# A change to a kernel

A Trainium2 kernel in raw Bass. Each change is traced through the code before it is run; then its result is given, and at the end why.

## The inputs

From the reference program:

~~~python
kernel_name = 'mk_prb_d1_jaxref_r8_7e4c6c'
~~~

The reference program's inputs, by name, type and shape:

~~~text
L0_attn_hidden_states: float32 [4, 1024, 128]
L0_attn_Wq: float32 [1024, 128]
L0_attn_Wk: float32 [1024, 128]
L0_attn_Wv: float32 [1024, 128]
L0_attn_Wa: float32 [16, 128]
L0_attn_ba: float32 [16]
L0_attn_Wb: float32 [16, 128]
L0_attn_bb: float32 [16]
L0_attn_conv_q_w: float32 [1024, 1, 4]
L0_attn_conv_q_b: float32 [1024]
L0_attn_conv_k_w: float32 [1024, 1, 4]
L0_attn_conv_k_b: float32 [1024]
L0_attn_conv_v_w: float32 [1024, 1, 4]
L0_attn_conv_v_b: float32 [1024]
L0_attn_Wg: float32 [1024, 128]
L0_attn_bg: float32 [1024]
L0_attn_Wo: float32 [128, 1024]
L0_ffn_gate_w: float32 [128, 8]
L0_ffn_gate_b: float32 [8]
L0_ffn_w1: float32 [8, 128, 512]
L0_ffn_b1: float32 [8, 512]
L0_ffn_w2: float32 [8, 512, 128]
L0_ffn_b2: float32 [8, 128]
~~~

## The kernel

This version passes the check below. Parts that the changes do not touch are left out, as marked.

~~~python
from contextlib import ExitStack
import concourse.bass as bass
from concourse import mybir
F32 = mybir.dt.float32
ALU = mybir.AluOpType
ACT = mybir.ActivationFunctionType
AX = mybir.AxisListType
B, T, D = 4, 1024, 128
H, DH = 16, 64
C = H * DH
TAPS = 4
E, FF = 8, 512
P = 128
S = B * T
# ... lines 15 to 17 left out
HP = C // P
# ... lines 19 to 23 left out
SAFE = 4.9
# ... lines 25 to 27 left out
CK = 64
NC = T // CK
NCH = B * NC
LAG = 7
LOG_LIMIT = 1500.0
class Tally:
    def __init__(self, sem, base=0, step=1):
        self.sem, self.base, self.step, self.n = sem, base, step, 0
    def on(self, ins):
        ins.then_inc(self.sem, self.step)
        self.n += self.step
        return self.n
    def wait(self, eng, n=None):
        eng.wait_ge(self.sem, self.base + (self.n if n is None else n))
def norm_and_route(nc, ctx, ps, PS, x, xT, res, route, ident, upto, la, log_beta, nb, bad, big, sems, dram):
    AROWS = 72
    with ExitStack() as c2:
        def sb(name, shape):
            return c2.enter_context(nc.sbuf_tensor(name, shape, F32))
        sem = lambda name: ctx.enter_context(nc.semaphore(name))
# ... lines 48 to 71 left out
        before = sb("before", [P, NT, E])
# ... lines 73 to 310 left out
def experts_and_project(nc, ctx, PS, ps, xT, nb, log_beta, n_now, c_now, res, route, ident, big, sems, dram):
# ... lines 312 to 317 left out
    with ExitStack() as c2:
        def sb(name, shape):
            return c2.enter_context(nc.sbuf_tensor(name, shape, F32))
        sem = lambda name: ctx.enter_context(nc.semaphore(name))
# ... lines 322 to 404 left out
        def _(pe):
            mm, turn = nc.tensor.matmul, nc.tensor.transpose
# ... lines 407 to 445 left out
            for u in range(ALL):
# ... lines 447 to 456 left out
                e, part = expert_part(u)
# ... lines 458 to 475 left out
        def _(act):
            act.wait_ge(taps_in, 6 * 16)
            act.wait_ge(b1_ps, 1)
            nc.scalar.activation(b1[:], ps[6][:, 0:E * KF], ACT.Copy).then_inc(b1_ready, 1)
            act.wait_ge(b1_ready, 1)
            def first_tap(u):
# ... lines 482 to 485 left out
                nc.scalar.activation(conv[:, u % NBUF, :], pair_of(u), ACT.Copy, scale=taps[:, hp, a, TAPS - 1:TAPS]).then_inc(tap_ready, 1)
# ... lines 487 to 515 left out
            for u in range(ALL + 2):
                if u < ALL:
                    first_tap(u)
                e, part = expert_part(u)
# ... lines 520 to 534 left out
        def _(dve):
# ... lines 536 to 542 left out
            def convolve(u):
                hp, a, b = step(u)
                dve.wait_ge(tap_ready, u + 1)
                for s in range(1, TAPS):
# ... lines 547 to 549 left out
                    d.scalar_tensor_tensor(out=out, in0=pair_of(u)[:, 0:T - s], scalar=taps[:, hp, a, TAPS - 1 - s:TAPS - s], in1=out,
                                           op0=ALU.mult, op1=ALU.add).then_inc(conv_ready if s == TAPS - 1 else conv_chain, 1)
# ... lines 552 to 564 left out
            def add_experts(n):
                dve.wait_ge(fetched[n // GT], 32 * GT)
                for i in range(2):
                    if i == 1:
                        dve.wait_ge(first_added, n + 1)
                    d.scalar_tensor_tensor(out=res[:, n, :], in0=back[:, i, n, :], scalar=route["share"][:, i, n:n + 1], in1=res[:, n, :],
                                           op0=ALU.mult, op1=ALU.add).then_inc(first_added if i == 0 else res_ready, 1)
            for u in range(ALL):
                convolve(u)
                e, part = expert_part(u)
# ... lines 575 to 592 left out
            for n in range(NT):
                add_experts(n)
            dve.wait_ge(n2_ready, 3)
def stream(nc, ctx, PS, ps, xT, ident, upto, la, nb, n_now, c_now, bad, unsafe, big, sems, dram, out):
# ... lines 597 to 628 stand in the diff
        row_in, row_out = sb("row_in", [P, 2, D]), sb("row_out", [P, 2, D])
        kmax, umax = sb("kmax", [P, NCH, HP]), sb("umax", [P, NCH, HP])
        mask_bf, ident_bf = sb("mask_bf", [P, HP, CK], BF16), sb("ident_bf", [P, P], BF16)
        bad_sum = sb("bad_sum", [P, 1])
        ones = sb("ones2", [P, P])
        head = [slice(0, CK), slice(CK, P)]
        top = [slice(0, W), slice(CK, CK + W)]
        low = [slice(W, CK), slice(CK + W, P)]
        wgo_in, setup, setup2, tri_ready = sems["wgo_in"], sem("setup"), sem("setup2"), sem("tri_ready")
        kq_in, v_here = [sem("kq_in%d" % i) for i in range(2)], [sem("v_in%d" % i) for i in range(2)]
        row_here, row_gone = [sem("row_in%d" % i) for i in range(2)], [sem("row_out%d" % i) for i in range(2)]
        (cum_ps, gb_ready, mask_ps, gam_ready, kgqg_ready, kq_ps, m_ready, p_ready, diag_ready, kt_ps, kd_ready, km_ready,
         vt_ps, nvc_ready, nv_ready, rows_ready, inv_chain, back_ready, x11_ready, d1_ps, gt_ready, d2_ps, x12_ready,
         z0_ps, r_ready, w_ps, w_ready, um_ready, s_ps, stg_ready, s_ready, y_ps, yc_ready, gate_ps, gate_ready, yg_ready,
         o_ps, o_ready) = [sem(n) for n in (
             "cum_ps gb_ready mask_ps gam_ready kgqg_ready kq_ps m_ready p_ready diag_ready kt_ps kd_ready km_ready "
# ... lines 645 to 650 stand in the diff
        bat = lambda g: g % B
        tok = lambda g: slice(bat(g) * T + tau(g) * CK, bat(g) * T + (tau(g) + 1) * CK)
        cols = lambda t, g: t[:, (bat(g) * NC + tau(g)) * HP:(bat(g) * NC + tau(g) + 1) * HP]
        col3 = lambda t, g: t[:, bat(g) * NC + tau(g), :]
        vec = lambda ap: ap.unsqueeze(2).broadcast_to([P, HP, CK])
        by_hp = lambda bank: ps[bank][:].rearrange("p (h t) -> p h t", h=HP)
        kq_pair = PS[:, 6:8, :].rearrange("p a (h i t) -> p (a h) i t", h=HP // 2, i=2)
        E_BANK, C_BANK, Z_BANK, S_BANK, Y_BANK, D_BANK = 0, 1, 2, 3, 4, 5
# ... lines 659 to 664 stand in the diff
                if f >= 2:
                    sp.wait_ge(kq_ps, f - 1)
                    sp.wait_ge(kt_ps, f - 1)
                    sp.wait_ge(kgqg_ready, f - 1)
                for i in range(2):
                    sp.dma_start(kq[:, f % 2, :, i, :], dram["qkv"][1 - i, :, tok(f)].rearrange("(h p) t -> p h t", p=P)).then_inc(kq_in[f % 2], 16)
            def load_v(c):
                if c >= 2:
                    sp.wait_ge(vt_ps, c - 1)
                sp.dma_start(v_in[:, c % 2, :, :], dram["qkv"][2, :, tok(c)].rearrange("(h p) t -> p h t", p=P)).then_inc(v_here[c % 2], 16)
            def rows(t, j, h):
                return t[tok(2 * j + h), :]
            def load_rows(j):
                if j >= 2:
                    sp.wait_ge(o_ready, j - 1)
                for h in range(2):
                    sp.dma_start(row_in[head[h], j % 2, :], rows(dram["res"], j, h)).then_inc(row_here[j % 2], 16)
            def store_rows(j):
                sp.wait_ge(o_ready, j + 1)
                for h in range(2):
                    sp.dma_start(rows(out.rearrange("b t d -> (b t) d"), j, h), row_out[head[h], j % 2, :]).then_inc(row_gone[j % 2], 16)
# ... lines 686 to 702 stand in the diff
        @block.tensor
        def _(pe):
            mm, turn = nc.tensor.matmul, nc.tensor.transpose
            pe.wait_ge(setup, 6)
            pe.wait_ge(wgo_in, 48)
            def cum(f):
                if f >= 1:
                    pe.wait_ge(gam_ready, f)
                for hp in range(HP):
                    for h in range(2):
                        k = (bat(f) * NC + tau(f)) * HP + hp
                        last = mm(ps[E_BANK][head[h], hp * CK:(hp + 1) * CK], la[head[h], k:k + 1].broadcast_to([CK, CK]), upto[head[h], head[h]],
                                  start=(hp == 0), stop=False, skip_group_check=True)
                last.then_inc(cum_ps, 1)
            def mask(f):
                pe.wait_ge(gb_ready, f + 1)
                mm(ps[E_BANK], ident_bf[:], mask_bf[:].rearrange("p h t -> p (h t)"), start=False, stop=True, skip_group_check=True).then_inc(mask_ps, 1)
            def keys_queries(f):
                pe.wait_ge(kq_in[f % 2], 32 * (f // 2 + 1))
                if f >= 1:
                    pe.wait_ge(p_ready, f)
                    pe.wait_ge(m_ready, f)
                for hp in range(HP):
                    for h in range(2):
# ... lines 727 to 760 stand in the diff
                    for h in range(2):
                        last = mm(d_ps[low[h], hp, :], mt[top[h], tau(c) % 2, bat(c), hp, W:CK], x11[top[h], bat(c) * HP + hp, :],
                                  start=True, stop=True)
# ... lines 764 to 771 stand in the diff
                                  start=True, stop=True)
                last.then_inc(d2_ps, 1)
            def chain_z0(c):
# ... lines 775 to 789 stand in the diff
                    for h in range(2):
                        last = mm(ps[Z_BANK][head[h], hp * CK:(hp + 1) * CK], xt[head[h], bat(c), hp, :], r[head[h], c % 2, hp, :],
                                  start=True, stop=True)
                last.then_inc(w_ps, 1)
            def chain_s(c):
                pe.wait_ge(w_ready, c + 1)
# ... lines 796 to 805 stand in the diff
                pe.wait_ge(p_ready, c + 1)
                if c >= 1:
                    pe.wait_ge(yc_ready, c)
                for hp in range(HP):
                    for h in range(2):
                        o = ps[Y_BANK][head[h], hp * CK:(hp + 1) * CK]
# ... lines 812 to 818 stand in the diff
                if c >= 1:
                    pe.wait_ge(yc_ready, c)
                    pe.wait_ge(s_ready, c)
                for j in range(4):
                    if j >= 2:
                        pe.wait_ge(gate_ready, 4 * t + j - 1)
                    for i in range(2):
                        hp = 2 * j + i
                        last = mm(ps[(Y_BANK, S_BANK)[j % 2]][:, i * B * CK:(i + 1) * B * CK], wg[:, hp * P:(hp + 1) * P],
                                  xT[:].rearrange("p (b t) -> p b t", b=B)[:, :, t * CK:(t + 1) * CK], start=True, stop=True)
                    last.then_inc(gate_ps, 1)
            def outputs(j):
                pe.wait_ge(yg_ready, 2 * j + 2)
                pe.wait_ge(x12_ready, min(2 * j + 3, NCH))
                if j >= 1:
                    pe.wait_ge(o_ready, j)
                for hp in range(HP):
# ... lines 836 to 867 stand in the diff
            last.then_inc(tail_ps, 1)
            for b in range(B):
                last = turn(ps[1][:, b * P:(b + 1) * P], la[:, b * P:(b + 1) * P], ident[:])
            last.then_inc(tail_ps, 1)
            pe.wait_ge(tail, 2)
            ends = gb[:].rearrange("p a h t -> p (a h t)")
            for i in range(2):
                last = turn(ps[2][0:8, i * P:(i + 1) * P], ends[:, i * 8:(i + 1) * 8], ident[:])
            last.then_inc(tail_ps, 1)
            pe.wait_ge(tail, 3)
            turn(ps[3][:, 0:8], ends[0:8, 256:256 + P], ident[0:8, 0:8]).then_inc(tail_ps, 1)
            pe.wait_ge(tail, 4)
            mm(ps[4][:, 0:1], ones[:], bad_sum[:], start=True, stop=True).then_inc(tail_ps, 1)
        @block.scalar
        def _(act):
            fn = nc.scalar.activation
            act.wait_ge(wgo_in, 48)
            def decays(f):
                act.wait_ge(cum_ps, f + 1)
                if f >= 2:
                    act.wait_ge(kgqg_ready, f - 1)
                fn(gb[:, f % 2, :, :], by_hp(E_BANK), ACT.Exp).then_inc(gb_ready, 1)
            def pair_decays(f):
                act.wait_ge(mask_ps, f + 1)
                if f >= 2:
                    act.wait_ge(p_ready, f - 1)
                    act.wait_ge(kd_ready, f - 1)
                for hp in range(HP):
                    last = fn(gam[:, f % 2, hp, :], ps[E_BANK][:, hp * CK:(hp + 1) * CK], ACT.Exp, bias=cols(nb, f)[:, hp:hp + 1])
                last.then_inc(gam_ready, 1)
            def values(c):
                act.wait_ge(vt_ps, c + 1)
                if c >= 2:
                    act.wait_ge(r_ready, c - 1)
                fn(nv[:, c % 2, :, :], by_hp(C_BANK), ACT.Copy).then_inc(nvc_ready, 1)
            def halves1(c):
                act.wait_ge(d1_ps, c + 1)
                if c >= 2:
                    act.wait_ge(d2_ps, c - 1)
                for h in range(2):
                    last = fn(gt[low[h], c % 2, :, :], d_ps[low[h], :, :], ACT.Copy)
                last.then_inc(gt_ready, 1)
            def halves2(c):
                act.wait_ge(d2_ps, c + 1)
                for h in range(2):
                    last = fn(xt[top[h], bat(c), :, W:CK], d_ps[top[h], :, :], ACT.Copy)
                last.then_inc(x12_ready, 1)
            def blocks11(t):
                act.wait_ge(back_ready, t + 1)
                for h in range(2):
                    x = xt[top[h], :, :, :].rearrange("p b h t -> p (b h) t")
                    last = fn(x[:, :, 0:W], x[:, :, W:CK], ACT.Copy)
                last.then_inc(x11_ready, 1)
            def diagonals(f):
                act.wait_ge(m_ready, f + 1)
                for h in range(2):
                    m = mt[low[h], tau(f) % 2, bat(f), :, :]
                    last = fn(m[:, :, 0:W], m[:, :, W:CK], ACT.Copy)
# ... lines 926 to 982 stand in the diff
        def _(pool):
            g = nc.gpsimd
            g.memset(ident_bf[:], 0.0).then_inc(setup2, 1)
            g.memset(prod[:, 0:P], 0.0).then_inc(setup2, 1)
            g.memset(ones[:], 1.0).then_inc(setup, 1)
            g.memset(st[:], 0.0).then_inc(setup, 1)
            g.memset(xt[:], 0.0).then_inc(setup, 1)
            g.memset(rows_x[:], 0.0).then_inc(setup2, 1)
            pool.wait_ge(setup2, 3)
            g.affine_select(out=ident_bf[:], in_=ident_bf[:], compare_op=ALU.not_equal, fill=1.0, base=0,
# ... lines 993 to 1036 stand in the diff
            dve.wait_ge(tri_ready, 1)
            for h in range(2):
# ... lines 1039 to 1070 stand in the diff
                if c >= 2:
                    dve.wait_ge(w_ps, c - 1)
                d.tensor_tensor(r[:, c % 2, :, :], nv[:, c % 2, :, :], by_hp(Z_BANK), ALU.subtract).then_inc(r_ready, 1)
            def scores(f):
                dve.wait_ge(kq_ps, f + 1)
                dve.wait_ge(gam_ready, f + 1)
                if f >= 2 * B:
                    dve.wait_ge(d1_ps, f - 2 * B + 1)
                d.scalar_tensor_tensor(out=mt[:, tau(f) % 2, bat(f), :, :], in0=kq_pair[:, :, 0, :], scalar=-1.0, in1=gam[:, f % 2, :, :],
                                       op0=ALU.mult, op1=ALU.mult).then_inc(m_ready, 1)
                if f >= RING:
# ... lines 1082 to 1125 stand in the diff
            long = lambda t: t[:].rearrange("p a h t -> p (a h t)")
            steps.on(d.tensor_tensor(flat(umax), flat(umax), flat(kmax), ALU.mult))
            steps.wait(dve)
            dve.wait_ge(kd_ready, NCH)
            dve.wait_ge(p_ready, NCH)
            d.tensor_tensor(long(gam)[:, 0:512], flat(umax), c_now[:], ALU.mult).then_inc(tail, 1)
            dve.wait_ge(tail_ps, 1)
            seg = lambda ap: ap.rearrange("p (a t) -> p a t", t=CK)
            push, moved = seg(long(r)[:, 0:512]), seg(long(r)[:, 512:1024])
            keep, keep_next = seg(long(nv)[:, 0:512]), seg(long(nv)[:, 512:1024])
            dve.wait_ge(w_ps, NCH)
            steps.on(d.tensor_copy(push, seg(ps[0][:])))
            dve.wait_ge(tail_in, 1)
            steps.wait(dve)
            back = 1
            while back < CK:
# ... lines 1142 to 1144 left out
                steps.wait(dve)
                steps.on(d.tensor_tensor(push[:, :, back:], push[:, :, back:], moved[:, :, back:], ALU.add))
                steps.wait(dve)
# ... lines 1148 to 1155 left out
            steps.wait(dve)
            piece = lambda start, t: ends[0:8, start + t * HP:start + (t + 1) * HP]
            for t in range(NC - 1):
                steps.on(d.tensor_tensor(piece(256, t + 1), piece(512 + P, t), piece(256, t), ALU.mult))
                steps.wait(dve)
                ins = d.tensor_tensor(piece(256, t + 1), piece(256, t + 1), piece(512, t), ALU.add)
                if t == NC - 2:
                    ins.then_inc(tail, 1)
                else:
                    steps.on(ins)
                    steps.wait(dve)
            dve.wait_ge(tail_ps, 4)
            steps.on(d.tensor_copy(ends[:, 24:32], ps[3][:, 0:8]))
            steps.wait(dve)
            steps.on(d.tensor_tensor(moved, keep, ends[:, 24:32].unsqueeze(2).broadcast_to([P, 8, CK]), ALU.mult))
# ... lines 1171 to 1177 stand in the diff
            dve.wait_ge(tail_ps, 5)
            good = P * 2 * 512
            d.tensor_scalar(unsafe[:], ps[4][:, 0:1], float(good) - 0.5, None, ALU.is_lt).then_inc(tail, 1)
            dve.wait_ge(tail, 5)
def replay(nc, ctx, dram, tag=""):
    HALF = DH // 2
    TB = 32
    NB = T // TB
    G = B * H
    with ExitStack() as c2:
        def sb(name, shape):
            return c2.enter_context(nc.sbuf_tensor(name + tag, shape, F32))
        sem = lambda name: ctx.enter_context(nc.semaphore(name + tag))
# ... lines 1191 to 1198 left out
        prod = sb("prod", [P, HALF, DH])
# ... lines 1200 to 1202 left out
        ab_in, norm_sq, norm_root = sem("ab_all_in"), sem("norm_sq"), sem("norm_root")
        blk_in = [sem(f"blk_in{i}") for i in range(2)]
        y_out = [sem(f"y_out{i}") for i in range(2)]
        y_ready, chain_s, state_ready, qprod_ready = sem("y_ready"), sem("step_chain"), sem("state_ready"), sem("qprod_ready")
# ... lines 1207 to 1231 left out
        def _(pool):
            with nc.gpsimd.Fori(0, NB // 2) as it:
                for t in range(2 * TB):
                    par, tt = divmod(t, TB)
                    pool.wait_ge(state_ready, it * (2 * TB) + t + 1)
                    nc.gpsimd.tensor_tensor(qprod[:, t % 2, :, :], state[:],
                                            qk[:, par, 0, :, tt:tt + 1].rearrange("p j o -> p o j").broadcast_to([P, HALF, DH]),
                                            ALU.mult).then_inc(qprod_ready, 1)
        @block.scalar
        def _(act):
# ... lines 1242 to 1251 left out
            for par in range(2):
                act.wait_ge(y_out[par], NB // 2 * 2 * B * 16 + 16)
        @block.vector
        def _(dve):
            PER = 2 * (7 + 5 * TB)
            dve.wait_ge(ab_in, 4 * B * 16)
# ... lines 1258 to 1261 left out
            with nc.vector.Fori(0, NB // 2) as it:
                chain = Tally(chain_s, base=it * PER + 1)
                for par in range(2):
# ... lines 1265 to 1273 left out
                    nc.vector.tensor_reduce(norm[:], sq[:].rearrange("p j t -> p t j"), AX.X, ALU.add).then_inc(norm_sq, 1)
# ... lines 1275 to 1281 left out
                    dve.wait_ge(y_out[par], it * (2 * B * 16) + 16)
# ... lines 1283 to 1305 left out
                    nc.vector.tensor_reduce(y[:, par, :, TB - 1], qprod[:, (TB - 1) % 2, :, :], AX.X, ALU.add).then_inc(y_ready, 1)
                assert chain.n == PER, (chain.n, PER)
def gate_and_output(nc, ctx, ps, xT, dram, out):
    with ExitStack() as c2:
        def sb(name, shape):
            return c2.enter_context(nc.sbuf_tensor(name, shape, F32))
        sem = lambda name: ctx.enter_context(nc.semaphore(name))
# ... lines 1313 to 1317 left out
        gate = sb("gate_all", [P, 2, HP, 512])
        w_in, g_ps, g_ready = sem("wgo_in_all"), sem("g_ps"), sem("g_ready")
        y_in = [sem(f"y_in{i}") for i in range(2)]
        gated, o_ps, o_ready, o_out = sem("gated"), sem("o_ps"), sem("o_ready"), sem("o_out")
# ... lines 1322 to 1384 left out
def build(nc, x, dram, out):
    with ExitStack() as ctx:
        I32 = mybir.dt.int32
        PS = ctx.enter_context(nc.psum_tensor("PS", [P, 8, 512], F32))
        ps = [PS[:, i, :] for i in range(8)]
        sb = lambda name, shape, dt=F32: ctx.enter_context(nc.sbuf_tensor(name, shape, dt))
        xT = sb("xT", [P, S])
        ident, upto = sb("ident", [P, P]), sb("upto", [P, P])
        la, nb, n_now, c_now = [sb(n, [P, NCH * HP]) for n in ("log_decay", "neg_cum", "k_norm", "c_now")]
        bad, unsafe = sb("bad", [P, 2]), sb("unsafe", [P, 1], I32)
        for name in ("moe_in", "moe_out"):
            dram[name] = nc.dram_tensor(name, (ROWS, D), F32, kind="Internal").ap()
        dram["res"] = nc.dram_tensor("res_scratch", (S, D), F32, kind="Internal").ap()
        big = {"wg": sb("wg", [P, C]), "wo": sb("wo", [P, HP, D]), "bg": sb("bg", [P, HP])}
        sems = {n: ctx.enter_context(nc.semaphore(n)) for n in ("taps_in", "moe_w_in", "wgo_in")}
        sems["w_in"] = [ctx.enter_context(nc.semaphore(f"w_in{a}")) for a in range(3)]
# ... lines 1401 to 1415 left out
def kernel(**inputs):
# ... lines 1417 to 1429 left out
    for name, a in laid.items():
        a = np.ascontiguousarray(a)
        arrays["in_" + name] = a
        dram[name] = nc.dram_tensor("in_" + name, a.shape, mybir.dt.from_np(a.dtype), kind="ExternalInput").ap()
    out = nc.dram_tensor("out_0", (B, T, D), F32, kind="ExternalOutput").ap()
    dram["ab"] = nc.dram_tensor("ab_scratch", (2 * H, S), F32, kind="Internal").ap()
    dram["qkv"] = nc.dram_tensor("qkv_scratch", (3, C, S), F32, kind="Internal").ap()
    dram["yT"] = nc.dram_tensor("y_scratch", (C, S), F32, kind="Internal").ap()
    dram["diag"] = nc.dram_tensor("diag_scratch", (4, 8 * 4, 32 * 32), F32, kind="Internal").ap()
    dram["inverse"] = nc.dram_tensor("inverse_scratch", (4, 8, 2, 4, 32 * 32), F32, kind="Internal").ap()
# ... lines 1440 to 1442 left out
~~~

## The check

Each version is built for the chip and then run in the instruction-level simulator with its race detector on. The run must end, and the outputs must be finite and agree with the reference within bounds. A version can fail by a data race, a semaphore race, a deadlock, NaN or inf, wrong values, a read of memory that it has not written, or a refusal by the build. The simulator fills memory that was never written with NaN and refuses most reads of bytes that still belong to an earlier tile.

## Change 1, to the kernel above

~~~diff
--- before.py
+++ after.py
@@ -597,32 +597,39 @@
     W = 32
     BF16 = mybir.dt.bfloat16
     NP = NCH // 2
-    SLOTS = NCH + LAG + 2
+    SLOTS = NCH + LAG + 3
+    LATE = LAG + 1
     with ExitStack() as c2:
         def sb(name, shape, dt=F32):
             return c2.enter_context(nc.sbuf_tensor(name, shape, dt))
         sem = lambda name: ctx.enter_context(nc.semaphore("s_" + name))
-        RING = 8
+        RING, RING_KD, RING_KG = 9, 8, 8
+        HALF = W // 2
+        SKEW = HALF * W + HALF
+        QUAD = HALF // 4
+        INV = 2 * (HALF - 1) + 1 + 16
         kq = sb("kq", [P, 2, HP, 2, CK])
         v_in = sb("v_in", [P, 2, HP, CK])
         gb = sb("gb", [P, 2, HP, CK])
         g_end = sb("g_end", [P, RING, HP])
         gam = sb("gam", [P, 2, HP, CK])
         mt = sb("mt", [P, 2, B, HP, CK])
-        kg, qg = sb("kg", [P, LAG, HP, CK]), sb("qg", [P, RING, HP, CK])
-        pT, kd = sb("pT", [P, RING, HP, CK]), sb("kd", [P, RING, HP, CK])
+        kg, qg = sb("kg", [P, RING_KG, HP, CK]), sb("qg", [P, RING, HP, CK])
+        pT, kd = sb("pT", [P, RING, HP, CK]), sb("kd", [P, RING_KD, HP, CK])
         nv = sb("nv", [P, 2, HP, CK])
         xt = sb("xt", [P, B, HP, CK])
         x11 = sb("x11", [P, B * HP, W])
-        rows_m = sb("rows_m", [P, W, W])
-        rows_x = sb("rows_x", [P, W, W])
+        rows_m = sb("rows_m", [P, 2 * SKEW])
+        rows_x = sb("rows_x", [P, 2 * SKEW])
+        x22 = sb("x22", [P, HALF, HALF])
+        half_way = sb("half_way", [P, HALF, HALF])
         prod = sb("prod", [P, W * W])
         gt = sb("gt", [P, 2, HP, W])
         r = sb("r", [P, 2, HP, CK])
-        w = sb("w", [P, 2, HP, CK])
+        w = sb("w", [P, HP, CK])
         st = sb("st", [P, B, HP, CK])
-        st_g = sb("st_g", [P, 2, HP, CK])
-        yc = sb("yc", [P, 2, HP, CK])
+        st_g = sb("st_g", [P, HP, CK])
+        yc = sb("yc", [P, HP, CK])
         gate = sb("gate", [P, HP, B, CK])
         yg = sb("yg", [P, 2, HP, CK])
         wg, wo, bg = big["wg"], big["wo"], big["bg"]
@@ -645,6 +652,7 @@
              "vt_ps nvc_ready nv_ready rows_ready inv_chain back_ready x11_ready d1_ps gt_ready d2_ps x12_ready "
              "z0_ps r_ready w_ps w_ready um_ready s_ps stg_ready s_ready y_ps yc_ready gate_ps gate_ready yg_ready "
              "o_ps o_ready").split()]
+        kt_copied = sem("kt_copied")
         tail, tail_ps, tail_in = sem("tail"), sem("tail_ps"), sem("tail_in")
         block = c2.enter_context(nc.Block())
         tau = lambda g: g // B
@@ -659,6 +667,8 @@
         d_ps = ps[D_BANK][:, 0:HP * W].rearrange("p (h t) -> p h t", h=HP)
         o_bank = ps[D_BANK][:, HP * W:HP * W + D]
         ok = lambda g: 0 <= g < NCH
+        square = lambda t: t[:, 0:W * W].rearrange("p (s r) -> p s r", s=W)
+        twin = lambda t: t[:].rearrange("p (k z) -> p k z", k=2)[:, :, 0:HALF * W].rearrange("p k (s r) -> p k s r", r=W)
         @block.sync
         def _(sp):
             def load_kq(f):
@@ -686,17 +696,18 @@
             load_kq(0)
             load_kq(1)
             load_v(0)
-            for i in range(SLOTS + 1):
-                c = i - LAG
+            load_v(1)
+            for i in range(SLOTS):
+                c, z = i - LATE, i - LAG
                 if i >= 1 and ok(i + 1):
                     load_kq(i + 1)
-                if c + 2 >= 1 and ok(c + 2):
-                    load_v(c + 2)
+                if z >= 0 and ok(z + 2):
+                    load_v(z + 2)
                 if c % 2 == 0 and ok(c):
                     load_rows(c // 2)
                 if c % 2 == 1 and ok(c - 3):
                     store_rows((c - 3) // 2)
-            for j in range((SLOTS - LAG - 3) // 2 + 1, NP):
+            for j in range((SLOTS - 1 - LATE - 3) // 2 + 1, NP):
                 store_rows(j)
             for i in range(2):
                 sp.wait_ge(row_gone[i], NP // 2 * 32)
@@ -727,34 +738,35 @@
                         last = mm(ps[6 + hp // 4][head[h], hp % 4 * P:(hp % 4 + 1) * P], kq[head[h], f % 2, hp, 0, :],
                                   kq[head[h], f % 2, hp, :, :].rearrange("p i t -> p (i t)"), start=True, stop=True)
                 last.then_inc(kq_ps, 1)
-            def turn_keys(f, c):
-                if ok(c + 1):
-                    pe.wait_ge(nvc_ready, c + 2)
+            def turn_keys(f, z):
+                if ok(z + 1):
+                    pe.wait_ge(nvc_ready, z + 2)
                 elif f >= 1:
-                    pe.wait_ge(kd_ready, f)
+                    pe.wait_ge(kt_copied, f)
                     pe.wait_ge(km_ready, f)
                 for hp in range(HP):
                     for h in range(2):
                         last = mm(ps[C_BANK][head[h], hp * CK:(hp + 1) * CK], kq[head[h], f % 2, hp, 0, :], ident[head[h], head[h]],
                                   start=True, stop=True)
                 last.then_inc(kt_ps, 1)
-            def turn_values(c, f):
-                pe.wait_ge(v_here[c % 2], 16 * (c // 2 + 1))
+            def turn_values(z, f):
+                pe.wait_ge(v_here[z % 2], 16 * (z // 2 + 1))
                 done = min(f, NCH)
                 if done >= 1:
-                    pe.wait_ge(kd_ready, done)
+                    pe.wait_ge(kt_copied, done)
                     pe.wait_ge(km_ready, done)
-                if c >= 1:
-                    pe.wait_ge(nvc_ready, c)
+                if z >= 1:
+                    pe.wait_ge(nvc_ready, z)
                 for hp in range(HP):
                     for h in range(2):
-                        last = mm(ps[C_BANK][head[h], hp * CK:(hp + 1) * CK], v_in[head[h], c % 2, hp, :], ident[head[h], head[h]],
+                        last = mm(ps[C_BANK][head[h], hp * CK:(hp + 1) * CK], v_in[head[h], z % 2, hp, :], ident[head[h], head[h]],
                                   start=True, stop=True)
                 last.then_inc(vt_ps, 1)
             def double1(c):
                 pe.wait_ge(back_ready, tau(c) + 1)
                 if c >= 1:
                     pe.wait_ge(gt_ready, c)
+                    pe.wait_ge(x12_ready, c)
                 if c >= 3:
                     pe.wait_ge(o_ready, (c - 1) // 2)
                 for hp in range(HP):
@@ -764,8 +776,6 @@
                 last.then_inc(d1_ps, 1)
             def double2(c):
                 pe.wait_ge(gt_ready, c + 1)
-                if c >= 1:
-                    pe.wait_ge(x12_ready, c)
                 for hp in range(HP):
                     for h in range(2):
                         last = mm(d_ps[top[h], hp, :], gt[low[h], c % 2, hp, :], xt[low[h], bat(c), hp, W:CK],
@@ -775,15 +785,15 @@
                 if c >= B:
                     pe.wait_ge(s_ready, c - B + 1)
                 pe.wait_ge(kgqg_ready, c + 1)
-                if c >= 1:
-                    pe.wait_ge(w_ready, c)
+                if c >= 2:
+                    pe.wait_ge(w_ready, c - 1)
                 for hp in range(HP):
                     for h in range(2):
-                        last = mm(ps[Z_BANK][head[h], hp * CK:(hp + 1) * CK], kg[head[h], c % LAG, hp, :], st[head[h], bat(c), hp, :],
+                        last = mm(ps[Z_BANK][head[h], hp * CK:(hp + 1) * CK], kg[head[h], c % RING_KG, hp, :], st[head[h], bat(c), hp, :],
                                   start=True, stop=True)
                 last.then_inc(z0_ps, 1)
             def chain_w(c):
-                pe.wait_ge(r_ready, c + 1)
+                pe.wait_ge(r_ready, min(c + 2, NCH))
                 pe.wait_ge(x12_ready, c + 1)
                 pe.wait_ge(x11_ready, tau(c) + 1)
                 for hp in range(HP):
@@ -796,10 +806,11 @@
                 pe.wait_ge(kd_ready, c + 1)
                 if c >= 1:
                     pe.wait_ge(s_ready, c)
-                pe.wait_ge(gate_ready, 4 * (tau(c) + 1))
+                if bat(c) == 1:
+                    pe.wait_ge(gate_ready, 4 * (tau(c) + 1))
                 for hp in range(HP):
                     for h in range(2):
-                        last = mm(ps[S_BANK][head[h], hp * CK:(hp + 1) * CK], kd[head[h], c % RING, hp, :], w[head[h], c % 2, hp, :],
+                        last = mm(ps[S_BANK][head[h], hp * CK:(hp + 1) * CK], kd[head[h], c % RING_KD, hp, :], w[head[h], hp, :],
                                   start=True, stop=True)
                 last.then_inc(s_ps, 1)
             def chain_y(c):
@@ -812,7 +823,7 @@
                         mm(o, st[head[h], bat(c), hp, :], qg[head[h], c % RING, hp, :], start=True, stop=False, skip_group_check=True)
                     for h in range(2):
                         o = ps[Y_BANK][head[h], hp * CK:(hp + 1) * CK]
-                        last = mm(o, w[head[h], c % 2, hp, :], pT[head[h], c % RING, hp, :], start=False, stop=True, skip_group_check=True)
+                        last = mm(o, w[head[h], hp, :], pT[head[h], c % RING, hp, :], start=False, stop=True, skip_group_check=True)
                 last.then_inc(y_ps, 1)
             def gates(c):
                 t = tau(c)
@@ -836,32 +847,33 @@
                     for h in range(2):
                         last = mm(o_bank[head[h], :], yg[:, h, hp, :], wo[:, hp, :], start=(hp == 0), stop=(hp == HP - 1), skip_group_check=True)
                 last.then_inc(o_ps, 1)
-            for i in range(SLOTS):
-                f, c = i, i - LAG
+            for i in range(-1, SLOTS):
+                f, z, c = i, i - LAG, i - LATE
+                if ok(z):
+                    chain_z0(z)
+                if ok(f + 1):
+                    cum(f + 1)
                 if ok(c):
                     double1(c)
-                    chain_z0(c)
-                if ok(f):
-                    cum(f)
-                if ok(c) and bat(c) == 0:
-                    gates(c)
-                if ok(c + 1):
-                    turn_values(c + 1, f)
                 if ok(f):
                     keys_queries(f)
                 if ok(c):
                     double2(c)
-                if ok(f):
-                    mask(f)
+                if ok(f + 1):
+                    mask(f + 1)
+                if ok(z + 1):
+                    turn_values(z + 1, f)
                 if ok(c):
                     chain_w(c)
-                if ok(f):
-                    turn_keys(f, c)
+                if ok(c) and bat(c) == 1:
+                    gates(c)
                 if c % 2 == 0 and ok(c - 2):
                     outputs((c - 2) // 2)
                 if ok(c):
                     chain_s(c)
                     chain_y(c)
+                if ok(f):
+                    turn_keys(f, z)
             pe.wait_ge(tail, 1)
             for b in range(B):
                 last = turn(ps[0][:, b * P:(b + 1) * P], gam[:].rearrange("p a h t -> p (a h t)")[:, b * P:(b + 1) * P], ident[:])
@@ -926,57 +938,54 @@
                 last.then_inc(diag_ready, 1)
             def updates(c):
                 act.wait_ge(w_ps, c + 1)
-                if c >= 2:
-                    act.wait_ge(y_ps, c - 1)
-                    act.wait_ge(um_ready, c - 1)
-                fn(w[:, c % 2, :, :], by_hp(Z_BANK), ACT.Copy).then_inc(w_ready, 1)
-            def end_keys(f):
+                if c >= 1:
+                    act.wait_ge(y_ps, c)
+                    act.wait_ge(um_ready, c)
+                fn(w[:], by_hp(Z_BANK), ACT.Copy).then_inc(w_ready, 1)
+            def copy_keys(f):
                 act.wait_ge(kt_ps, f + 1)
-                act.wait_ge(gam_ready, f + 1)
-                if f >= RING:
-                    act.wait_ge(s_ps, f - RING + 1)
-                for hp in range(HP):
-                    last = fn(kd[:, f % RING, hp, :], ps[C_BANK][:, hp * CK:(hp + 1) * CK], ACT.Copy, scale=gam[:, f % 2, hp, CK - 1:CK])
-                last.then_inc(kd_ready, 1)
+                if f >= RING_KD:
+                    act.wait_ge(s_ps, f - RING_KD + 1)
+                fn(kd[:, f % RING_KD, :, :], by_hp(C_BANK), ACT.Copy).then_inc(kt_copied, 1)
             def results(c):
                 act.wait_ge(y_ps, c + 1)
-                if c >= 2:
-                    act.wait_ge(yg_ready, c - 1)
-                fn(yc[:, c % 2, :, :], by_hp(Y_BANK), ACT.Copy).then_inc(yc_ready, 1)
+                if c >= 1:
+                    act.wait_ge(yg_ready, c)
+                fn(yc[:], by_hp(Y_BANK), ACT.Copy).then_inc(yc_ready, 1)
             def gates(c):
                 t = tau(c)
                 for j in range(4):
                     act.wait_ge(gate_ps, 4 * t + j + 1)
-                    if j == 0 and c >= 1:
-                        act.wait_ge(yg_ready, c)
+                    if j == 0 and t >= 1:
+                        act.wait_ge(yg_ready, B * t)
                     for i in range(2):
                         hp = 2 * j + i
                         last = fn(gate[:, hp, :, :], ps[(Y_BANK, S_BANK)[j % 2]][:, i * B * CK:(i + 1) * B * CK].rearrange("p (b t) -> p b t", b=B),
                                   ACT.Silu, bias=bg[:, hp:hp + 1])
                     last.then_inc(gate_ready, 1)
-            for i in range(SLOTS):
-                f, c = i, i - LAG
-                if ok(c) and bat(c) == 0:
-                    blocks11(tau(c))
+            for i in range(-1, SLOTS):
+                f, z, c = i, i - LAG, i - LATE
+                if ok(f + 1):
+                    decays(f + 1)
                 if ok(c):
                     halves1(c)
-                if ok(f):
-                    decays(f)
-                if ok(c) and bat(c) == 0:
-                    gates(c)
-                if ok(c + 1):
-                    values(c + 1)
-                if ok(c):
+                    if bat(c) == 0:
+                        blocks11(tau(c))
                     halves2(c)
-                if ok(f):
-                    pair_decays(f)
+                if ok(f + 1):
+                    pair_decays(f + 1)
                 if ok(c):
                     updates(c)
+                if ok(z + 1):
+                    values(z + 1)
+                if ok(c) and bat(c) == 1:
+                    gates(c)
                 if ok(f):
-                    end_keys(f)
                     diagonals(f)
                 if ok(c):
                     results(c)
+                if ok(f):
+                    copy_keys(f)
             act.wait_ge(tail_ps, 2)
             fn(nv[:].rearrange("p a h t -> p (a h t)")[:, 0:512], ps[1][:], ACT.Exp).then_inc(tail_in, 1)
         @block.gpsimd
@@ -993,44 +1002,52 @@
                             pattern=[[-1, P]], channel_multiplier=1).then_inc(setup, 1)
             g.affine_select(out=prod[:, 0:P], in_=prod[:, 0:P], compare_op=ALU.is_ge, fill=-1e30, base=0,
                             pattern=[[1, P]], channel_multiplier=-1).then_inc(tri_ready, 1)
-            g.memset(rows_x[:].rearrange("p s t -> p (s t)")[:, 0:W * W:W + 1], 1.0).then_inc(setup2, 1)
+            g.memset(rows_x[:, 0:W * W:W + 1], 1.0).then_inc(setup2, 1)
             def decayed(f):
                 pool.wait_ge(gb_ready, f + 1)
                 pool.wait_ge(kq_in[f % 2], 32 * (f // 2 + 1))
-                if f >= LAG:
-                    pool.wait_ge(z0_ps, f - LAG + 1)
+                if f >= RING_KG:
+                    pool.wait_ge(z0_ps, f - RING_KG + 1)
                 if f >= RING:
                     pool.wait_ge(y_ps, f - RING + 1)
                     pool.wait_ge(stg_ready, f - RING + 1)
-                g.tensor_tensor(kg[:, f % LAG, :, :], kq[:, f % 2, :, 0, :], gb[:, f % 2, :, :], ALU.mult)
+                g.tensor_tensor(kg[:, f % RING_KG, :, :], kq[:, f % 2, :, 0, :], gb[:, f % 2, :, :], ALU.mult)
                 g.tensor_copy(g_end[:, f % RING, :], gb[:, f % 2, :, CK - 1])
                 g.tensor_tensor(qg[:, f % RING, :, :], kq[:, f % 2, :, 1, :], gb[:, f % 2, :, :], ALU.mult).then_inc(kgqg_ready, 1)
+            def end_keys(f):
+                pool.wait_ge(kt_copied, f + 1)
+                pool.wait_ge(gam_ready, f + 1)
+                g.tensor_tensor(kd[:, f % RING_KD, :, :], kd[:, f % RING_KD, :, :], vec(gam[:, f % 2, :, CK - 1]), ALU.mult).then_inc(kd_ready, 1)
             def values(c):
                 pool.wait_ge(nvc_ready, c + 1)
                 g.tensor_tensor(nv[:, c % 2, :, :], nv[:, c % 2, :, :], vec(cols(n_now, c)), ALU.mult).then_inc(nv_ready, 1)
             def old_state(c):
                 if c >= B:
                     pool.wait_ge(s_ready, c - B + 1)
-                if c >= 2:
-                    pool.wait_ge(s_ready, c - 1)
+                if c >= 1:
+                    pool.wait_ge(s_ready, c)
                 pool.wait_ge(kgqg_ready, c + 1)
-                g.tensor_tensor(st_g[:, c % 2, :, :], st[:, bat(c), :, :], vec(g_end[:, c % RING, :]), ALU.mult).then_inc(stg_ready, 1)
+                g.tensor_tensor(st_g[:], st[:, bat(c), :, :], vec(g_end[:, c % RING, :]), ALU.mult).then_inc(stg_ready, 1)
             def gated(c):
                 pool.wait_ge(yc_ready, c + 1)
                 pool.wait_ge(gate_ready, 4 * (tau(c) + 1))
                 if c >= 2:
                     pool.wait_ge(o_ps, (c - 2) // 2 + 1)
-                g.tensor_tensor(yg[:, c % 2, :, :], yc[:, c % 2, :, :], gate[:, :, bat(c), :], ALU.mult).then_inc(yg_ready, 1)
-            for i in range(SLOTS):
-                f, c = i, i - LAG
-                if ok(c - 1):
+                g.tensor_tensor(yg[:, c % 2, :, :], yc[:], gate[:, :, bat(c), :], ALU.mult).then_inc(yg_ready, 1)
+            for i in range(-1, SLOTS):
+                f, z, c = i, i - LAG, i - LATE
+                if ok(f):
+                    decayed(f)
+                if ok(f - 1):
+                    end_keys(f - 1)
+                if ok(c - 1) and bat(c - 1):
                     gated(c - 1)
                 if ok(c):
                     old_state(c)
-                if ok(f):
-                    decayed(f)
-                if ok(c + 1):
-                    values(c + 1)
+                if ok(z + 1):
+                    values(z + 1)
+                if ok(c - 1) and bat(c - 1) == 0:
+                    gated(c - 1)
         @block.vector
         def _(dve):
             d = nc.vector
@@ -1039,32 +1056,52 @@
                 d.tensor_copy(mask_bf[head[h], :, :], prod[head[h], head[h]].unsqueeze(1).broadcast_to([CK, HP, CK])).then_inc(setup, 1)
             dve.wait_ge(setup, 6)
             dve.wait_ge(setup2, 4)
-            def invert(t, lo, hi):
+            def load_blocks(t):
+                dve.wait_ge(diag_ready, B * (t + 1))
+                if t >= 1:
+                    dve.wait_ge(back_ready, t)
+                d.transpose(square(rows_m), mt[:, t % 2, :, :, 0:W].rearrange("p b h t -> p t (b h)")).then_inc(rows_ready, 1)
+            def product(i, shape, in0, in1, sums):
+                n = shape[0] * shape[1] * shape[2]
+                p = prod[:, 0:n].rearrange("p (a b r) -> p a b r", a=shape[0], b=shape[1])
+                if i:
+                    dve.wait_ge(inv_chain, i)
+                d.tensor_tensor(p, in0, in1, ALU.mult).then_inc(inv_chain, 1)
+                dve.wait_ge(inv_chain, i + 1)
+                d.tensor_reduce(sums, p, AX.X, ALU.add).then_inc(inv_chain, 1)
+            def invert_rows(t, lo, hi):
                 if lo == 1:
-                    dve.wait_ge(diag_ready, B * (t + 1))
-                    if t >= 1:
-                        dve.wait_ge(back_ready, t)
-                    d.transpose(rows_m[:],
-                                mt[:, t % 2, :, :, 0:W].rearrange("p b h t -> p t (b h)")).then_inc(rows_ready, 1)
                     dve.wait_ge(rows_ready, t + 1)
-                base = t * 2 * (W - 1)
                 for n in range(lo, hi):
-                    i = base + 2 * (n - 1)
-                    p = prod[:, 0:n * n].rearrange("p (s r) -> p s r", s=n)
-                    if i:
-                        dve.wait_ge(inv_chain, i)
-                    d.tensor_tensor(p, rows_x[:, 0:n, 0:n], rows_m[:, n:n + 1, 0:n].broadcast_to([P, n, n]), ALU.mult).then_inc(inv_chain, 1)
-                    dve.wait_ge(inv_chain, i + 1)
-                    d.tensor_reduce(rows_x[:, 0:n, n], p, AX.X, ALU.add).then_inc(inv_chain, 1)
+                    product(t * INV + 2 * (n - 1), (2, n, n), twin(rows_x)[:, :, 0:n, 0:n],
+                            twin(rows_m)[:, :, n:n + 1, 0:n].broadcast_to([P, 2, n, n]), twin(rows_x)[:, :, 0:n, n])
+            def turn_x22(t):
+                i = t * INV + 2 * (HALF - 1)
+                dve.wait_ge(inv_chain, i)
+                d.tensor_copy(x22[:], square(rows_x)[:, HALF:W, HALF:W].rearrange("p u t -> p t u")).then_inc(inv_chain, 1)
+            def left_products(t, lo, hi):
+                for k in range(lo, hi):
+                    s0 = k * QUAD
+                    shape = (QUAD, HALF, HALF - s0)
+                    product(t * INV + 2 * (HALF - 1) + 1 + 2 * k, shape,
+                            square(rows_m)[:, HALF:W, s0:HALF].unsqueeze(1).broadcast_to([P, *shape]),
+                            square(rows_x)[:, s0:s0 + QUAD, s0:HALF].unsqueeze(2).broadcast_to([P, *shape]), half_way[:, s0:s0 + QUAD, :])
+            def right_products(t, lo, hi):
+                for k in range(lo, hi):
+                    t0 = k * QUAD
+                    shape = (HALF, QUAD, t0 + QUAD)
+                    product(t * INV + 2 * (HALF - 1) + 1 + 8 + 2 * k, shape,
+                            x22[:, t0:t0 + QUAD, 0:t0 + QUAD].unsqueeze(1).broadcast_to([P, *shape]),
+                            half_way[:, :, 0:t0 + QUAD].unsqueeze(2).broadcast_to([P, *shape]),
+                            square(rows_x)[:, 0:HALF, HALF + t0:HALF + t0 + QUAD])
             def give_back(t):
-                dve.wait_ge(inv_chain, (t + 1) * 2 * (W - 1))
+                dve.wait_ge(inv_chain, (t + 1) * INV)
                 if t >= 1:
                     dve.wait_ge(d1_ps, B * t)
-                if t >= 1:
                     dve.wait_ge(w_ps, B * t)
-                d.transpose(x11[:].rearrange("p m s -> p s m"), rows_x[:])
+                d.transpose(x11[:].rearrange("p m s -> p s m"), square(rows_x))
                 d.transpose(xt[:, :, :, W:CK].rearrange("p b h t -> p t (b h)"),
-                            rows_x[:].rearrange("p s t -> p t s")).then_inc(back_ready, 1)
+                            square(rows_x).rearrange("p s t -> p t s")).then_inc(back_ready, 1)
             def residual(c):
                 dve.wait_ge(z0_ps, c + 1)
                 dve.wait_ge(nv_ready, c + 1)
@@ -1082,44 +1119,65 @@
                     dve.wait_ge(y_ps, f - RING + 1)
                 d.tensor_tensor(pT[:, f % RING, :, :], kq_pair[:, :, 1, :], gam[:, f % 2, :, :], ALU.mult).then_inc(p_ready, 1)
             def key_peaks(f):
-                dve.wait_ge(kd_ready, f + 1)
+                dve.wait_ge(kt_copied, f + 1)
                 d.tensor_reduce(col3(kmax, f), by_hp(C_BANK), AX.X, ALU.max, apply_absolute_value=True).then_inc(km_ready, 1)
             def update_peaks(c):
                 dve.wait_ge(w_ready, c + 1)
-                d.tensor_reduce(col3(umax, c), w[:, c % 2, :, :], AX.X, ALU.max, apply_absolute_value=True).then_inc(um_ready, 1)
+                d.tensor_reduce(col3(umax, c), w[:], AX.X, ALU.max, apply_absolute_value=True).then_inc(um_ready, 1)
             def new_state(c):
                 dve.wait_ge(s_ps, c + 1)
                 dve.wait_ge(stg_ready, c + 1)
                 dve.wait_ge(y_ps, c + 1)
-                d.tensor_tensor(st[:, bat(c), :, :], st_g[:, c % 2, :, :], by_hp(S_BANK), ALU.add).then_inc(s_ready, 1)
+                d.tensor_tensor(st[:, bat(c), :, :], st_g[:], by_hp(S_BANK), ALU.add).then_inc(s_ready, 1)
             def finish(j):
                 dve.wait_ge(o_ps, j + 1)
                 dve.wait_ge(row_here[j % 2], 32 * (j // 2 + 1))
                 if j >= 2:
                     dve.wait_ge(row_gone[j % 2], 32 * (j // 2))
                 d.tensor_tensor(row_out[:, j % 2, :], row_in[:, j % 2, :], o_bank, ALU.add).then_inc(o_ready, 1)
-            CUT = (1, 22, 28, W)
-            for i in range(SLOTS):
-                f, c = i, i - LAG
-                third = i % B
-                t = tau(i) - 1
-                if ok(c):
-                    residual(c)
-                if third < 3 and 0 <= t < NC:
-                    invert(t, CUT[third], CUT[third + 1])
+            for i in range(-1, SLOTS):
+                f, z, c = i, i - LAG, i - LATE
+                part = f % B
+                t = f // B - 1
+                inverse = 0 <= t < NC
+                if ok(c - 1):
+                    new_state(c - 1)
+                if ok(f - 1):
+                    key_peaks(f - 1)
+                if ok(z):
+                    residual(z)
+                if inverse and part == 0:
+                    load_blocks(t)
+                    invert_rows(t, 1, 5)
+                elif inverse and part == 1:
+                    invert_rows(t, 11, 13)
+                elif inverse and part == 2:
+                    left_products(t, 1, 2)
+                elif inverse and part == 3:
+                    right_products(t, 2, 3)
                 if ok(f):
                     scores(f)
+                if inverse and part == 0:
+                    invert_rows(t, 5, 8)
+                elif inverse and part == 1:
+                    invert_rows(t, 13, 16)
+                elif inverse and part == 2:
+                    left_products(t, 2, 4)
+                elif inverse and part == 3:
+                    right_products(t, 3, 4)
+                    give_back(t)
                 if ok(c):
                     update_peaks(c)
-                if third == 2 and 0 <= t < NC:
-                    give_back(t)
-                if ok(f):
-                    key_peaks(f)
                 if c % 2 == 0 and ok(c - 2):
                     finish((c - 2) // 2)
-                if ok(c):
-                    new_state(c)
-            steps = Tally(inv_chain, base=NC * 2 * (W - 1))
+                if inverse and part == 0:
+                    invert_rows(t, 8, 11)
+                elif inverse and part == 1:
+                    turn_x22(t)
+                    left_products(t, 0, 1)
+                elif inverse and part == 2:
+                    right_products(t, 0, 2)
+            steps = Tally(inv_chain, base=NC * INV)
             dve.wait_ge(um_ready, NCH)
             dve.wait_ge(km_ready, NCH)
             flat = lambda t: t[:].rearrange("p n h -> p (n h)")
@@ -1171,7 +1229,7 @@
             steps.wait(dve)
             steps.on(d.tensor_tensor(push, push, moved, ALU.add))
             steps.wait(dve)
-            steps.on(d.tensor_scalar(long(yc)[:, 0:512], long(r)[:, 0:512], SAFE, None, ALU.is_le, ALU.add,
+            steps.on(d.tensor_scalar(yc[:].rearrange("p h t -> p (h t)"), long(r)[:, 0:512], SAFE, None, ALU.is_le, ALU.add,
                                      accum_out=bad[:, 1:2]))
             steps.wait(dve)
             d.tensor_reduce(bad_sum[:], bad[:], AX.X, ALU.add).then_inc(tail, 1)
~~~

### Trace

1. Hunks in order.
- Constants and buffers: SLOTS 74, LATE 8, RING 9, RING_KD 8, RING_KG 8, INV 47. `w`, `st_g`, `yc` become single. `x22`, `half_way` are new, and `rows_m`/`rows_x` are flat 1056.
- New semaphore `kt_copied`, views `square`, `twin`.
- SP: `load_v(1)` early, loads keyed on z, store tail.
- PE helpers: waits for banks C (1), Z (2), S (3), D (5); PE loop from -1.
- ACT: single-buffer waits, `copy_keys`, gates at bat 1, new order.
- Pool: `end_keys` scales `kd` in place, `gated` is split.
- DVE: blocked inverse, later `give_back`, `new_state`/`key_peaks` one slot later, Tally base, `yc` tail view.

2. Space. Outer bytes per partition: xT 16384, ident+upto 1024, four decay tables 8192, bad+unsafe 12, wg+wo 8192, bg 32: 33836.
Stream: kq 8192, v_in 4096, gb 4096, g_end 288, gam 4096, mt 16384, kg 16384, qg 18432, pT 18432, kd 16384, nv 4096, xt 8192, x11 4096, rows 8448, x22+half_way 2048, prod 4096, gt 2048, r 4096, w 2048, st 8192, st_g 2048, yc 2048, gate 8192, yg 4096, row_in+row_out 2048, peaks 4096, mask_bf 1024, ident_bf 256, bad_sum 4, ones 512: 178468.
Total 212304. The Trainium skill's SBUF page leaves about 208 KiB after the descriptor scratch, here about 212,800. That leaves about 500 bytes, enough for padding of the three tiny tiles. Lines 1401-1415 are left out, so an unseen outer tile cannot be excluded. Growth is 2336 bytes.

3. Does `twin` address the second diagonal block? SKEW = 528 = 16*32+16, so k=1 starts at square[16,16]. With n at most 15 the columns never wrap. Highest read of `rows_m` is 528+15*32+14 = 1022, below the 1024 written by `load_blocks`. `rows_x` is memset whole, then ones go at step 33.

4. Chain counts. Rows n=1..15 run as 1-5, 5-8, 8-11, 11-13, 13-16: 30 increments. `turn_x22` waits t*47+30 and makes 31. Left k=0 (part 1), 1, then 2-3 (part 2) start at 31, 33, 35, 37; right k=0-1 (part 2), 2, 3 (part 3) at 39, 41, 43, 45. End 47 = INV. Tail base is 16*47 = 752, consistent. Each product waits for all earlier links, closing RAW on `prod`, `x22`, `half_way` and `rows_x`.

5. Arithmetic. rows_x[s,n] is L(n,s). `half_way[s,u]` = sum over r from s0 of m(16+u,r)*rows_x[s,r]; entries r<s are memset zeros, so starting at s0 loses nothing. `x22[t,u]` = L22(t,u), zero above its diagonal. The right product yields the sum over u up to t0+3 for rows_x[s,16+t]. That is L22*m21*L11, the correct block. Prod sizes: 4*16*16 = 1024 and 16*4*16 = 1024 fit; output shapes match (QUAD,HALF) and (HALF,QUAD). Operands have three free dimensions, within `s3s3d3_tt`.

6. `give_back(t)` at i=4t+7. It needs `d1_ps` 4t and `w_ps` 4t, i.e. chain_w(4t-1), c=4t-1, the same slot. Cycle? chain_w waits r_ready min(c+2, NCH)=4t+1, from residual(z=4t), issued earlier in that DVE slot. Before it PE needs scores(f-1), `kt_copied` f and `km_ready` f, all earlier on DVE or in the previous slot. No cycle. double1(4t) at i=4t+8 follows; `load_blocks(t+1)` at i=4t+8 waits `back_ready` t+1, protecting `rows_x`.

7. Bank Z. Sequence at slot i: z0(z), residual(z), w(z-1), updates(z-1), z0(z+1). chain_w(z-1) waits r_ready z+1; chain_z0(z+1) waits w_ready z, which is updates(z-1). For z=10: r_ready 11, then w_ready 10. The last trip c=63 is clamped to 64. `r` slot: residual(z) waits w_ps z-1, chain_w(z-2). Closed.

8. Bank C. turn_values(z+1,f) waits `kt_copied` f and `km_ready` f, both readers of keys f-1. turn_keys(f,z) waits nvc_ready z+2, from values(z+1). At f=1 with no values it waits `kt_copied` 1 and `km_ready` 1. key_peaks waits `kt_copied`, so ACT and DVE do not collide. key_peaks(63) runs at f=64.

9. `kd` in place. ACT writes after s_ps f-7, chain_s(f-8); c=f-8 is in the same slot, before turn_keys on PE. Pool waits `kt_copied` f+1 and `gam_ready`; PE waits `kd_ready` c+1. pair_decays(f) waits p_ready f-1 and kd_ready f-1, so gam slot f-2 is free. In slot f, pair_decays(f+1) needs kd_ready f from end_keys(f-1), whose input was copied in slot f-1. No cycle.

10. Rings. Slot f%9 held f-9: y_ps f-8 and stg_ready f-8 name it exactly, for `qg`, `pT`, `g_end`. kg: z0_ps f-7 is chain_z0(f-8), run in slot f-1. mt reuse: scores(f) waits d1_ps f-7, double1(f-8), ahead of keys_queries(f) on PE.

11. Single buffers. `w`: updates(c) waits y_ps c and um_ready c; y follows s on PE, whose matmuls complete in order. `st_g`: old_state(c) waits s_ready c, whose new_state(c-1) read it. `yc`: results(c) waits yg_ready c. For c=5, gated(4) is last on Pool and waits gate_ready 8, which ACT produces before results(5). For c=6, gated(5) comes ahead of old_state(6), with gates done.

12. Gates at c=4t+1. PE waits yc_ready c and s_ready c; new_state(c-1) leads the DVE slot and needs only previous-slot work. ACT gates come after updates and values, both fed before PE gates. ACT waits yg_ready 4t, so all old gate reads are done. chain_s(4t+1) waits gate_ready 4(t+1), freeing S and Y; other c rely on s_ready and yc_ready. chain_s(4t) uses a bank no gate matmul has touched since.

13. Bank D. double1(c) now waits x12_ready c and o_ready (c-1)//2. At c=3 that is o_ready 1 from finish(0) at c=2. outputs(0) at c=2 waits yg_ready 2 (gated(1), slot c=2) and x12_ready 3 (halves2(2)). double2 inherits x12_ready c from double1 on the same queue. Moving blocks11 behind halves1 is safe: it reads `xt` after back_ready and before halves2 on the strict FIFO of ACT. That is only a WAR whose writer also waits d2_ps. The gap is shorter, and no semaphore stands between those two; this stays a small doubt, as the Trainium skill warns only of same-engine RAW.

14. First and last trips. i=-1 runs cum(0), decays(0), mask(0), pair_decays(0) and nothing else. decayed(0) follows at i=0. i=72 (c=64) runs gated(63), outputs(31), new_state(63), finish(31). i=73 (c=65) stores j=31, and the remaining range starts at (74-1-8-3)//2+1 = 32 = NP, empty. Inverse t=15 covers f=64..67, and double1(60) is at i=68.

15. SP. load_v(z+2) waits vt_ps z+1, turn_values(z) from slot i-1. load_kq(i+1) waits counts i, including turn_keys(i-1), all previous slot. The v semaphores alternate, so no two in-flight loads share one.

16. Tail. gam is rewritten after kd_ready 64 and p_ready 64. The `yc` write follows finish(31), whose o_ps 32 implies yg_ready 64, so gated(63) has read it. `yc` is flattened to 512, matching the input; `long` is applied only to still four-dimensional tiles in printed lines.

17. Weighing. No wrong count, open reader or cycle was found. The riskiest access is the in-place `kd` scaling with shared bank C, closed by `pool.wait_ge(kt_copied, f + 1)` and PE's `kd_ready` wait. Residual risks are the margin of about 500 bytes and the ACT WAR. The forecast is a pass.

Verdict before the run: it passes the check (chance of passing: 83 in 100).

### Result

The version failed with a data race.

~~~text
PsumBankConflict: PSUM bank conflict (core 0): PE WRITE(PS) and the earlier DVE READ(PS) both use PSUM bank 2, partitions 0-31, and nothing orders them: the earlier instruction is DVE instruction #630 and engine PE is only synchronized with DVE instructions through #629.
Prior Instruction I-22549 : DVE TensorTensor wait:S[s_nv_ready]>=1 out=[dt.float32@r_set:[[1024, 128], [1, 512]]] in=[dt.float32@nv_set:[[1024, 128], [1, 512]], dt.float32@PS_set+1024:[[4096, 128], [1, 512]]] op=AluOpType.subtract  update:S[s_r_ready]++1
Current Instruction I-5183 :  PE Matmult wait:S[s_kgqg_ready]>=2 out=[dt.float32@PS_set+1024:[[4096, 64], [1, 64]]] in=[dt.float32@st_set+512:[[2048, 64], [1, 64]], dt.float32@kg_set+512:[[4096, 64], [1, 64]]] start_tensor_calc=True stop_tensor_calc=True tile_size=(64, 64) tile_position=(0, 0) 
~~~

## Trying a fix

The message sets a PE write of bank 2 by `chain_z0(1)` (its own wait is `kgqg_ready` at 2) against DVE #630, `residual(0)`, which reads that bank and raises `r_ready` to 1. The change turned `if c >= 1` with `w_ready` at c into `if c >= 2` with c - 1. From c = 2 on, `w_ready` c - 1 comes from `updates(c - 2)`, behind `chain_w(c - 2)`, which waited for `r_ready` c; so `residual(c - 1)` has read the bank. At c = 1 no `chain_w` has run yet, and nothing covers `residual(0)`. The repair must order each `chain_z0(c)` behind `residual(c - 1)`. A wait for `r_ready` at c does so, while restoring the old `w_ready` wait would deadlock: `chain_w(0)` now follows `chain_z0(1)`. No other printed bank lacks its first-trip wait.

~~~diff
--- before.py
+++ after.py
@@ -786,4 +786,6 @@
                     pe.wait_ge(s_ready, c - B + 1)
                 pe.wait_ge(kgqg_ready, c + 1)
+                if c >= 1:
+                    pe.wait_ge(r_ready, c)
                 if c >= 2:
                     pe.wait_ge(w_ready, c - 1)
~~~

`chain_z0(1)` now waits for `residual(0)`, issued one slot earlier on DVE and fed by `chain_z0(0)` and `values(0)`, so no cycle arises. For c of 2 and more, `chain_w(c - 2)` already waited for the same `r_ready` count, so the wait adds no dependency. No count or space total changes. What remains is a second conflict that the early stop hid, in later slots or in the tail, parts of which are left out; a pass is likely. Chance of passing: 85 in 100.

The patched version failed with a data race.

~~~text
RaceCondition: Single-core race (core 0)
WRITE(xt) without proper synchronization with prior op READ(xt) which is Activation instruction #447, but this WRITE is only synchronized with Activation instructions through #446.
Prior Instruction I-18713 : ACT Activation wait:S[s_back_ready]>=1 out=[dt.float32@xt_set:[[2048, 32], [64, 32], [1, 32]]] in=[dt.float32@xt_set+32:[[2048, 32], [64, 32], [1, 32]], 0, 1, 0] func=ActivationFunctionType.Copy 
Current Instruction I-18716 : ACT Activation wait:S[s_d2_ps]>=1 out=[dt.float32@xt_set+32:[[2048, 32], [64, 8], [1, 32]]] in=[dt.float32@PS_set+2560:[[4096, 32], [1, 256]], 0, 1, 0] func=ActivationFunctionType.Copy 
~~~

### A second try, on top of the first

The run shows the first fault gone and a second one that it hid. This one is the doubt in step 13 of the trace. ACT #447 is a copy of `blocks11`, started on `back_ready` 1, and it reads `xt` from column 32 on. The later write to the same columns is `halves2(0)`, started on `d2_ps` 1. Before the change `blocks11` stood ahead of `halves1`, whose `gt_ready` leads through `double2` to `d2_ps`, so that wait also covered the read. The change puts `blocks11` between `halves1` and `halves2`. Now `d2_ps` shows ACT done only through #446, and queue order does not count as completion. `halves2(c)` therefore has to wait for `x11_ready` at `tau(c) + 1`, which the last copy of `blocks11` raises; this keeps the new order.

~~~diff
--- before.py
+++ after.py
@@ -923,4 +923,5 @@
                 last.then_inc(gt_ready, 1)
             def halves2(c):
+                act.wait_ge(x11_ready, tau(c) + 1)
                 act.wait_ge(d2_ps, c + 1)
                 for h in range(2):
~~~

`blocks11(tau(c))` is issued on ACT before `halves2(c)` for every c, so the count arrives without help from a later instruction and no cycle can form. Its last copy completes after its first, so both reads are covered. No count or space total changes. Other same-engine overwrites in the printed code pass through a semaphore that another engine raised. A third hidden conflict, most likely in a later slot or in the tail, remains the risk. Chance of passing: 83 in 100.

The patched version passed the check.

The run confirms that both added waits together pass; the first patched run shows the first wait clears its message. The patched version was not run on a chip. It orders both pairs that the messages name. For c of 2 and more the `r_ready` wait repeats order already present, and so does the `x11_ready` wait outside batch 0; `halves2(4t)` now also waits for `blocks11(t)` to complete. "pass through a semaphore that another engine raised" is false: `prod` is reused on DVE behind its own `inv_chain`.

## Why change 1 failed

The first rule is the Trainium skill's PSUM page: two engines on one bank and quadrant must be ordered. In the old code `w_ready` 1 implied `updates(0)`, `chain_w(0)` and `r_ready` 1. A chip is exposed too: overlap raises `PSUM_COLLISION` and can corrupt the read, and an early write replaces Z(0). Whether the timing overlaps is not run.

The second rule is the check's, for these two ACT instructions: the write of `halves2(0)` over bytes that the earlier `blocks11` reads needs a wait or an explicit drain that implies that read's completion.

The trace in hindsight. Step 7 went wrong. It wrote "chain_z0(z+1) waits w_ready z", tried only z=10, clamped the last trip and ended "Closed". For z+1=1 the guard `if c >= 2` is false, so that wait does not exist. Step 14's first trips stopped at i=0 and never reached i=7 and 8, where z=0 and z=1 enter.

Step 13 named the second gap, called the move safe and kept only a small doubt, which step 17 repeats. Citing the writer's `d2_ps` wait closed nothing, because after the move that wait covers ACT only up to `halves1`, which now stands ahead of `blocks11`. The message from the first patched run shows that this gap alone fails the check once the first is mended. The Trainium skill states the missing-wait hazard for same-engine read-after-write; for this write-after-read the runs show what the check demands, not that a chip would go wrong.

To carry over. When a change relaxes a wait or its guard, as here from `c >= 1` with count c to `c >= 2` with count c-1, trace each trip the guard now skips and find which other wait orders the access after every earlier conflicting one to the same buffer or PSUM bank. When an instruction moves past the increment that published its completion, redo the chain that relied on it.
